# A change to a kernel

A Trainium2 kernel in raw Bass. Each change is traced through the code before it is run; then its result is given, and at the end why.

## The inputs

From the reference program:

~~~python
kernel_name = 'mk_adaln_ffn_d2_seqx_r4_6dad5e'
~~~

The reference program's inputs, by name, type and shape:

~~~text
x: float32 [8, 256, 1024]
itok_B_0_7: int32 [8]
itok_B_0_23: int32 [8]
L0_cond_W: float32 [1024, 1024]
L0_cond_Wr: float32 [8, 1024]
L0_cond_A: float32 [8, 16, 1024]
L0_cond_B: float32 [8, 1024, 16]
L0_ffn_route_w: float32 [8, 1024]
L0_ffn_A: float32 [8, 16, 1024]
L0_ffn_Bw: float32 [8, 1024, 16]
L1_cond_W: float32 [1024, 1024]
L1_cond_b: float32 [1024]
L1_cond_lora_As: float32 [32, 1024, 16]
L1_cond_lora_Bs: float32 [32, 16, 1024]
L1_ffn_W_base: float32 [1024, 1024]
L1_ffn_b_base: float32 [1024]
L1_ffn_W_router: float32 [8, 1024]
L1_ffn_A: float32 [8, 16, 1024]
L1_ffn_B: float32 [8, 1024, 16]
~~~

## The kernel

This version passes the check below. Parts that the changes do not touch are left out, as marked.

~~~python
from contextlib import ExitStack
import concourse.bass as bass
from concourse import mybir
P = 128
F32 = mybir.dt.float32
F32R = mybir.dt.float32r
U32 = mybir.dt.uint32
I32 = mybir.dt.int32
ALU = mybir.AluOpType
ACT = mybir.ActivationFunctionType
def adaln_ffn(nc, x, lang_ids, slot_ids, W0, Wr0, A0c, B0, route_w, A0f, Bw, W1, b1, lora_As, lora_Bs,
              Wb, b_base, W_router, A1, B1, out):
    NB, SEQ, D = x.shape
    T = NB * SEQ
    NT = T // P
    TPB = SEQ // P
    K = D // P
    E, R, _ = A0c.shape
    ER = E * R
    RC = E + ER
    C0C = ER + E + RC
    MC = RC + D
    MW = MC + R
    ZC = R + RC
    HALF = D // 2
    PART = MW // 3
    Y_OF = [(0, PART - ZC), (PART - ZC, PART), (2 * PART - ZC, PART)]
    LANG_BIAS = 5.0
    GROUPS = [(0, 3), (3, 3), (6, 2)]
# ... lines 30 to 32 left out
    fe_hi_dram = nc.dram_tensor("fe_hi_dram", (P + 1, MC), F32, kind="Internal").ap()
    fe_lo_dram = nc.dram_tensor("fe_lo_dram", (P + 1, MC), F32, kind="Internal").ap()
    b1_dram = nc.dram_tensor("b1_dram", (P, D), F32, kind="Internal").ap()
    x1_dram = nc.dram_tensor("x1_dram", (P, D), F32, kind="Internal").ap()
    ctx = ExitStack()
    with ctx:
        def sb(name, shape, dt=F32, where=None):
            return (where or ctx).enter_context(nc.sbuf_tensor(name, shape, dt))
        def sem(name):
            return ctx.enter_context(nc.semaphore(name))
# ... lines 43 to 50 left out
        ws_hi = [sb(f"ws_hi{i}", [P, D], F32R) for i in range(2)]
        ws_lo = [sb(f"ws_lo{i}", [P, D], F32R) for i in range(2)]
# ... lines 53 to 55 left out
        ids = sb("ids", [1, 2 * NB], I32)
# ... lines 57 to 63 left out
        hg, wh, wz = sb("hg", [P, ER]), sb("wh", [P, ER]), sb("wz", [P, ER])
# ... lines 65 to 67 left out
        def gate_tiles(n):
            return dict(lg=sb(f"lg{n}", [P, E]), mx=sb(f"mx{n}", [P, 8]), ix=sb(f"ix{n}", [P, 8], U32),
                        ixf=sb(f"ixf{n}", [P, 2]), ex=sb(f"ex{n}", [P, 1]), den=sb(f"den{n}", [P, 1]),
                        w=sb(f"w{n}", [P, 2]), ga=sb(f"ga{n}", [P, E]), gb=sb(f"gb{n}", [P, E]),
                        g=sb(f"g{n}", [P, E]))
        G0, G1, GT = gate_tiles("c"), gate_tiles("f"), gate_tiles("t")
        with ExitStack() as first:
            wraw = [sb(f"wraw{i}", [P, D], where=first) for i in (0, 1)] + wraw_late
            R0T = sb("R0T", [P, K, 2 * RC], F32R, first)
            R0Thi, R0Tlo = R0T[:, :, 0:RC], R0T[:, :, RC:2 * RC]
            a0f, a0c = sb("a0f", [P, D], where=first), sb("a0c", [P, D], where=first)
            routers = sb("routers", [E, 2, D], where=first)
            b0raw, bwraw = sb("b0raw", [P, D], where=first), sb("bwraw", [P, D], where=first)
            bw_j, b1_j = sb("bw_j", [P, D], where=first), sb("b1_j", [P, D], where=first)
            b0hi, b0lo = sb("b0hi", [P, D], F32R, first), sb("b0lo", [P, D], F32R, first)
            xin_first, x1_first = sb("xin_first", [P, D], where=first), sb("x1_first", [P, D], where=first)
            xT_first = [sb("xThi_first", [P, D], F32R, first), sb("xTlo_first", [P, D], F32R, first)]
        with ExitStack() as before_m:
            sb("below_b_acc", [P, (K - 1) * MW + R], where=before_m)
            b_acc = sb("b_acc", [P, MC], where=before_m)
        Mhi = sb("Mhi", [P, K, MW], F32R)
        Mlo = sb("Mlo", [P, K, MW], F32R)
        with ExitStack() as second:
            WbThi, WbTlo = sb("WbThi", [P, K, MC], F32R, second), sb("WbTlo", [P, K, MC], F32R, second)
        B1Thi, B1Tlo = ws_hi[0], ws_lo[0]
# ... lines 93 to 98 left out
        banks = ctx.enter_context(nc.psum_tensor("banks", [P, 8, 512], F32))
        pm = [banks[:, i, :] for i in range(3)]
        p0, pt = banks[:, 3, :], banks[:, 4, :]
        big = [banks[:, 5 + i, :] for i in range(3)]
        pt_h1, pt_hg, pt_wz, pt_wh = (pt[:, P * i:P * (i + 1)] for i in range(4))
# ... lines 104 to 107 left out
        ids_in, lang_in, brow_in, bbase_in = sem("ids_in"), sem("lang_in"), sem("brow_in"), sem("bbase_in")
        a0f_in, a0c_in, r0_in = sem("a0f_in"), sem("a0c_in"), sem("r0_in")
        b0_in, bw_in, b1_in = sem("b0_in"), sem("bw_in"), sem("b1_in")
        bw_j_ready, b1_j_ready, b1_stored = sem("bw_j_ready"), sem("b1_j_ready"), sem("b1_stored")
        x1_stored = sem("x1_stored")
        wr0_in, a1_in, r1_in, bs_in = (sem(n) for n in ("wr0_in", "a1_in", "r1_in", "bs_in"))
        x0_in = sem("x0_in")
        wraw_in = [sem(f"wraw_in{i}") for i in range(4)]
        unit_done, unit_hi, unit_lo = sem("unit_done"), sem("unit_hi"), sem("unit_lo")
# ... lines 117 to 120 left out
        fe_done, fe_hi, fe_lo, fe_stored = sem("fe_done"), sem("fe_hi"), sem("fe_lo"), sem("fe_stored")
        bcol_turned, bcol_ready, acc_step = sem("bcol_turned"), sem("bcol_ready"), sem("acc_step")
        bias_done, brow_hi, brow_lo = sem("bias_done"), sem("brow_hi"), sem("brow_lo")
        w1_hi, w1_lo = sem("w1_hi"), sem("w1_lo")
        m_done, m_hi, m_lo = sem("m_done"), sem("m_hi"), sem("m_lo")
# ... lines 126 to 134 left out
        hg_ready, thg_done, hgT_hi, hgT_lo = sem("hg_ready"), sem("thg_done"), sem("hgT_hi"), sem("hgT_lo")
        z0_done, wh_ready, twh_done = sem("z0_done"), sem("wh_ready"), sem("twh_done")
        whT_hi, whT_lo = sem("whT_hi"), sem("whT_lo")
        xl_done, x1_ready, tx1_done = sem("xl_done"), sem("x1_ready"), sem("tx1_done")
# ... lines 139 to 145 left out
        def rows(t, k):
            return t[:, k * P:(k + 1) * P]
        def turn_rc(a, router, thi, tlo, c0, split, waits, router_first):
            units = []
            for k0, n in GROUPS:
                moves = []
                for j in range(n):
                    ao, ro = (j * RC + E, j * RC) if router_first else (j * RC, j * RC + ER)
                    moves += [(ao, ER, split(a, k0 + j)), (ro, E, split(router, k0 + j))]
                dst = [t[:, k0:k0 + n, c0:c0 + RC] for t in (thi, tlo)]
                units.append((moves, dst, (n * RC, "p (k c) -> p k c", dict(k=n)), 1.0, waits))
            return units
        def strided(t, j):
            return t[:, j::K]
        def by_j(t):
            return t[:, :].rearrange("p (e j r) -> p j e r", e=E, j=K)
        def j_first(t):
            return t[:, :].rearrange("p (j e r) -> p j e r", e=E, j=K)
        def turn_b(src, thi, tlo, scale, waits):
            return [([(i * P, P, rows(src, j0 + i)) for i in range(4)],
                     [t[:, :].rearrange("p (o j) -> p o j", j=K)[:, :, j0:j0 + 4] for t in (thi, tlo)],
                     (512, "p (j o) -> p o j", dict(j=4)), scale, waits) for j0 in (0, 4)]
        units_r0 = turn_rc(a0f, routers[:, 1, :], R0Thi, R0Tlo, 0, strided, [(a0f_in, 16), (r0_in, 16)], True)
        units_a0 = turn_rc(a0c, routers[:, 0, :], C0hi, C0lo, 0, rows, [(a0c_in, 16), (wr0_in, 16)], False)
        units_bw = turn_b(bw_j, BwThi, BwTlo, 1.0, [(bw_j_ready, 1)])
        units_b1 = turn_b(wraw[2], B1Thi, B1Tlo, 2.0, [(wraw_in[2], 16 * 9)])
        units_wb = []
        for o in range(K):
            for k0 in (0, 4):
# ... lines 175 to 178 left out
        units_r1 = turn_rc(a0c, routers[:, 0, :], WbThi, WbTlo, 0, rows, [(a1_in, 16), (r1_in, 16)], True)
        units_bs = [([(i * P, P, rows(bwraw, k0 + i)) for i in range(4)],
                     [t[:, k0 * P:(k0 + 4) * P] for t in (ws_hi[1], ws_lo[1])],
                     (512, None, {}), 1.0, [(bs_in, 16 * NB)]) for k0 in (0, 4)]
        units_first = units_r0 + units_a0 + units_bw
        units_second = units_wb + units_r1 + units_bs
        NU1 = len(units_first)
        NU2 = NU1 + len(units_second)
        def unit_bank(q):
            return big[q % 3] if q < NU2 else (p0, pt)[q - NU2]
        def psum_of(q, unit):
            width, how, dims = unit[2]
            v = unit_bank(q)[:, 0:width]
            return v.rearrange(how, **dims) if how else v
        def split_of(hi, lo, k):
            return rows(hi, k), rows(lo, k)
        CHUNKS = [(0, 388), (388, 388), (776, MC - 776)]
        M_BANKS = [pm, big]
        c0_sums = [t[:, 0:4 * RC].rearrange("p (k c) -> p k c", k=4) for t in (a0f, x1_first)]
        XT_BANKS, XL_BANKS = big[1:3], big[0:2]
        XT_FIRST, XL_FIRST = pm[0:2], [pm[2], p0]
        X1T_BANKS = [big[2], big[0]]
        X1T_FIRST, XT_SECOND = [p0, pt], pm[1:3]
        def wait_earlier(eng, s, n):
            if not isinstance(n, int) or n > 0:
                eng.wait_ge(s, n)
        @block.sync
        def _(sp):
# ... lines 207 to 209 left out
            def load_b(raw, src, s):
                sp.dma_start(raw[:, :].rearrange("p (e c) -> p e c", e=E),
                             src.rearrange("e (p j) r -> p e (j r)", j=K)).then_inc(s, 16)
            for j in range(K):
                if j >= 4:
                    sp.wait_ge(w0_hi, j - 3)
                    sp.wait_ge(w0_lo, j - 3)
                sp.dma_start(wraw[j % 4][:, :], w0v[:, j, :]).then_inc(wraw_in[j % 4], 16)
                if j == 3:
                    sp.dma_start(routers[:, 0, :], Wr0).then_inc(wr0_in, 16)
                if j == 5:
                    load_b(b0raw, B0, b0_in)
            sp.dma_start(xin_first[:, :], xf[0:P, :]).then_inc(x0_in, 16)
            sp.dma_start(a0c[:, :], A0c.rearrange("e r d -> (e r) d")).then_inc(a0c_in, 16)
            load_b(bwraw, Bw, bw_in)
            sp.dma_start(brow[:, :], b1.rearrange("(k p) -> k p", k=K)).then_inc(brow_in, 16)
            for o in range(K):
                if o < 4:
                    sp.wait_ge(w0_hi, o + 5)
                    sp.wait_ge(w0_lo, o + 5)
                else:
                    sp.wait_ge(unit_done, NU1 + 2 * (o - 4) + 2)
                sp.dma_start(wraw[o % 4][:, :], Wb[o * P:(o + 1) * P, :]).then_inc(wraw_in[o % 4], 16)
                if o == 3:
                    sp.wait_ge(b0_lo, 1)
                    load_b(b0raw, B1, b1_in)
                    sp.wait_ge(unit_done, 6)
                    sp.dma_start(a0c[:, :], A1.rearrange("e r d -> (e r) d")).then_inc(a1_in, 16)
                    sp.dma_start(routers[:, 0, :], W_router).then_inc(r1_in, 16)
            sp.wait_ge(ids_in, 32)
            sp.wait_ge(bw_j_ready, 1)
            for b in range(NB):
                slot = sp.value_load(ids[0:1, NB + b:NB + b + 1], min_val=0, max_val=lora_Bs.shape[0] - 1)
                sp.dma_start(bwraw[b * R:(b + 1) * R, :],
                             lora_Bs[bass.ds(slot, 1), :, :].rearrange("s r d -> (s r) d")).then_inc(bs_in, 16)
            w1v = W1.rearrange("(m p) i -> p m i", p=P)
            for par in range(2):
                sp.wait_ge(unit_done, NU1 + 2 * (6 + par) + 2)
                sp.dma_start(wraw[2 + par][:, :].rearrange("p (m c) -> p m c", m=K),
                             w1v[:, :, par * P:(par + 1) * P]).then_inc(wraw_in[2 + par], 16)
            sp.wait_ge(b1_j_ready, 1)
            sp.dma_start(b1_dram, b1_j[:, :]).then_inc(b1_stored, 16)
            sp.wait_ge(x1_ready, 2)
            sp.dma_start(x1_dram, x1_first[:, :]).then_inc(x1_stored, 16)
            sp.wait_ge(fe_hi, 3)
            sp.wait_ge(fe_lo, 3)
            sp.dma_start(fe_hi_dram[0:P, :], Mhi[:, K - 1, R:MW].bitcast(F32)).then_inc(fe_stored, 16)
            sp.dma_start(fe_lo_dram[0:P, :], Mlo[:, K - 1, R:MW].bitcast(F32)).then_inc(fe_stored, 16)
            sp.wait_ge(acc_step, 1)
            sp.dma_start(b_acc[0:1, RC:MC], b_base.rearrange("(a o) -> a o", a=1)).then_inc(bbase_in, 16)
            with sp.Fori(0, K // 2 - 1) as i:
                for par in range(2):
                    sp.wait_ge(w1_hi, i * 2 + par + 1)
                    sp.wait_ge(w1_lo, i * 2 + par + 1)
                    sp.dma_start(wraw[2 + par][:, :].rearrange("p (m c) -> p m c", m=K),
                                 w1v[:, :, bass.ds((i * 2 + 2 + par) * P, P)]).then_inc(wraw_in[2 + par], 16)
            blocks = [(0, fe_hi_dram), (32, fe_lo_dram), (64, fe_hi_dram)]
            def load_e(b):
                for p, src in blocks:
                    sp.dma_start(Ebuf[p:p + R, :].bitcast(F32), src[bass.ds(b * R, R), 0:RC]).then_inc(e_in, 16)
            def load_f(b):
                for p, src in blocks:
                    sp.dma_start(Fbuf[p:p + R, :].bitcast(F32), src[bass.ds(b * R, R), RC:MC]).then_inc(f_in, 16)
            def load_as(b, guard):
                slot = sp.value_load(ids[0:1, bass.ds(NB + b, 1)], min_val=0, max_val=lora_As.shape[0] - 1)
                src = lora_As[bass.ds(slot, 1), :, :].rearrange("s (k p) r -> p (s k) r", p=P)
                if guard:
                    sp.wait_ge(as_hi, b)
                    sp.wait_ge(as_lo, b)
                sp.dma_start(asraw[:, :, :], src).then_inc(as_in, 16)
            def load_x(t, turn):
                sp.dma_start(xin[turn][:, :], xf[bass.ds(t * P, P), :]).then_inc(x_in[turn], 16)
            sp.wait_ge(w1_hi, K - 1)
            sp.wait_ge(w1_lo, K - 1)
            sp.wait_ge(b1_stored, 16)
            sp.dma_start(wraw[2][:, :], b1_dram).then_inc(wraw_in[2], 16)
            sp.wait_ge(w1_hi, K)
            sp.wait_ge(w1_lo, K)
            sp.wait_ge(x1_stored, 16)
            sp.dma_start(wraw[3][:, :], x1_dram).then_inc(wraw_in[3], 16)
            load_as(0, False)
# ... lines 291 to 326 left out
            for par in range(2):
                slot_dmas(NT - 2 + par, par, NB - 1, True, False)
            sp.wait_ge(y_out, 16 * (NT - 1 + len(Y_OF)))
        @block.gpsimd
        def _(gp):
            gp.memset(ident[:, :], 0.0).then_inc(gp_step, 1)
            gp.wait_ge(gp_step, 1)
            gp.affine_select(out=ident[:, :], in_=ident[:, :], compare_op=ALU.not_equal, fill=1.0,
                             base=0, pattern=[[-1, P]], channel_multiplier=1).then_inc(ident_ready, 1)
            gp.dma_start(ids[0:1, 0:NB], lang_ids.rearrange("(a b) -> a b", a=1)).then_inc(ids_in, 16)
            gp.dma_start(ids[0:1, NB:2 * NB], slot_ids.rearrange("(a b) -> a b", a=1)).then_inc(ids_in, 16)
            gp.dma_start(lang[:, :], lang_ids.rearrange("(a b) -> a b", a=1).broadcast_to([P, NB])).then_inc(lang_in, 16)
            gp.iota(iota[:, :], pattern=[[1, E]], base=0, channel_multiplier=0,
                    allow_small_or_imprecise_dtypes=True).then_inc(gp_step, 1)
            gp.memset(ones[:, :], 1.0).then_inc(gp_step, 1)
            gp.wait_ge(bw_in, 16)
            gp.tensor_copy(j_first(bw_j), by_j(bwraw)).then_inc(bw_j_ready, 1)
            gp.wait_ge(b1_in, 16)
            gp.tensor_copy(j_first(b1_j), by_j(b0raw)).then_inc(b1_j_ready, 1)
            gp.wait_ge(m_done, 3 * K)
            gp.memset(Fbuf[:, :].bitcast(F32), 0.0).then_inc(memsets_done, 1)
        @block.scalar
        def _(act):
            def copy_units(q0, units):
                for q, unit in enumerate(units, q0):
                    act.wait_ge(unit_done, q + 1)
                    act.activation(unit[1][0], psum_of(q, unit), ACT.Copy, scale=unit[3]).then_inc(unit_hi, 1)
            def hi_half(done, nth, dst, src, ready):
                act.wait_ge(done, nth)
                act.activation(dst, src, ACT.Copy).then_inc(ready, 1)
            copy_units(0, units_r0[0:1])
            for j in range(K):
                act.wait_ge(wraw_in[j % 4], 16 * (j // 4 + 1))
                if j >= 2:
                    act.wait_ge(w0_used, j - 1)
                act.activation(ws_hi[j % 2][:, :], wraw[j % 4][:, :], ACT.Copy).then_inc(w0_hi, 1)
                if j == 0:
                    copy_units(1, units_r0[1:3])
                if j == 6:
                    act.wait_ge(b0_in, 16)
                    act.activation(j_first(b0hi), by_j(b0raw), ACT.Copy).then_inc(b0_hi, 1)
            act.wait_ge(w0_used, K)
            for g in range(2):
# ... lines 370 to 378 left out
            def xT_part(t, xT, at=XT_BANKS):
                wait_earlier(act, p0_done, t)
                for h in range(2):
                    hi_half(tx_done, t * 2 + h + 1, xT[0][:, h * HALF:(h + 1) * HALF], at[h][:, :], xT_hi)
            def exp0(t):
                act.wait_ge(max0_ready, t + 1)
                act.activation(G0["ex"][:, :], G0["mx"][:, 0:1], ACT.Exp, bias=G0["mx"][:, 1:2], scale=-1.0)\
                   .then_inc(exp0_ready, 1)
            def exp1(t):
                act.wait_ge(max1_ready, t + 1)
                act.activation(G1["ex"][:, :], G1["mx"][:, 0:1], ACT.Exp, bias=G1["mx"][:, 1:2], scale=-1.0)\
                   .then_inc(exp1_ready, 1)
            def hgT_part(t):
                wait_earlier(act, z0_done, t)
                hi_half(thg_done, t + 1, hgThi[:, :], pt_hg, hgT_hi)
            def whT_part(t):
                wait_earlier(act, xl_done, t * 2)
                hi_half(twh_done, t + 1, whThi[:, :], pt_wh, whT_hi)
            def x1T_part(t, turn, at=X1T_BANKS):
                wait_earlier(act, main_done, t * 3 - 3)
                for h in range(2):
                    hi_half(tx1_done, t * 2 + h + 1, x1T[turn][0][:, h * HALF:(h + 1) * HALF],
                            at[h], x1T_hi)
            def hsT_part(t):
                wait_earlier(act, main_done, t * 3)
                hi_half(ths_done, t + 1, hsT[:, :], pt_h1[0:96, :], hsT_ready)
            def wzT_part(t):
                wait_earlier(act, main_done, t * 3)
                hi_half(twz_done, t + 1, wzThi[:, :], pt_wz, wzT_hi)
            def as_part(b):
                act.wait_ge(as_in, b * 16 + 16)
                wait_earlier(act, h1_done, b * 2)
                act.activation(Mhi[:, :, 0:R], asraw[:, :, :], ACT.Copy).then_inc(as_hi, 1)
            def wb_tiles(o0, o1):
                copy_units(NU1 + 2 * o0, units_wb[2 * o0:2 * o1])
            wb_tiles(0, 1)
            exp0(0)
            wb_tiles(1, 3)
            hgT_part(0)
            wb_tiles(3, 6)
            whT_part(0)
            wb_tiles(6, K)
            copy_units(NU1 + 2 * K, units_r1 + units_bs)
            act.wait_ge(wraw_in[2], 80)
            act.activation(ws_hi[0][:, :], wraw[2][:, :], ACT.Copy).then_inc(w1_hi, 1)
            act.wait_ge(x1_stored, 16)
            for c, (c0, n) in enumerate(CHUNKS):
                act.wait_ge(fe_done, c + 1)
                act.activation(Mhi[:, K - 1, R + c0:R + c0 + n], pm[c][:, 0:n], ACT.Copy, scale=2.0).then_inc(fe_hi, 1)
            act.wait_ge(wraw_in[3], 80)
            act.activation(ws_hi[1][:, :], wraw[3][:, :], ACT.Copy).then_inc(w1_hi, 1)
            act.wait_ge(fe_stored, 32)
            def keep_m(i, par, chunks=range(3)):
                for c in chunks:
                    c0, n = CHUNKS[c]
                    act.wait_ge(m_done, i * 6 + par * 3 + c + 1)
                    act.activation(Mhi[:, bass.ds(i * 2 + par, 1), R + c0:R + c0 + n],
                                   M_BANKS[par][c][:, 0:n].unsqueeze(1), ACT.Copy).then_inc(m_hi, 1)
            with act.Fori(0, K // 2 - 1) as i:
                for par in range(2):
                    keep_m(i, par)
                    act.wait_ge(wraw_in[2 + par], i * 16 + 16 * 6)
                    act.activation(ws_hi[par][:, :], wraw[2 + par][:, :], ACT.Copy).then_inc(w1_hi, 1)
            keep_m(K // 2 - 1, 0)
            copy_units(NU2, units_b1)
            as_part(0)
            for c, (c0, n) in enumerate(CHUNKS):
                act.wait_ge(bias_done, c + 1)
                act.activation(Mhi[0:1, K - 1, R + c0:R + c0 + n], pm[c][0:1, 0:n], ACT.Copy).then_inc(brow_hi, 1)
            act.wait_ge(fe_stored, 64)
            keep_m(K // 2 - 1, 1, (0, 1))
# ... lines 450 to 452 left out
            keep_m(K // 2 - 1, 1, (2,))
            def slot(m, par, b, has_a, has_n):
                if has_a:
                    exp0(m + 1)
# ... lines 457 to 476 left out
        def _(dve):
            def lo(out_, src, hi, scale=1.0):
                return dve.scalar_tensor_tensor(out=out_, in0=src, scalar=scale, in1=hi.bitcast(F32),
                                                op0=ALU.mult, op1=ALU.subtract)
            def lo_units(q0, units):
                for q, unit in enumerate(units, q0):
                    dve.wait_ge(unit_hi, q + 1)
                    lo(unit[1][1], psum_of(q, unit), unit[1][0], unit[3]).then_inc(unit_lo, 1)
# ... lines 485 to 523 left out
            def xT_part(t, xT, at=XT_BANKS):
                for h in range(2):
                    dve.wait_ge(xT_hi, t * 2 + h + 1)
                    s = slice(h * HALF, (h + 1) * HALF)
                    lo(xT[1][:, s], at[h][:, :], xT[0][:, s]).then_inc(xT_lo, 1)
            G_STEPS = 8
            def iota_there():
                dve.wait_ge(gp_step, 2)
            def spread(out_, h, g):
                return dve.tensor_tensor(out_.rearrange("p (e r) -> p e r", e=E), h.rearrange("p (e r) -> p e r", e=E),
                                         g[:, :].unsqueeze(2).broadcast_to([P, E, R]), ALU.mult)
            def gates0(t, b):
                dve.wait_ge(p0_done, t + 1)
                dve.tensor_tensor(G0["lg"][:, :], p0[:, ER:ER + E], bias[:, bass.ds(b * E, E)], ALU.add).then_inc(lg0_ready, 1)
                iota_there()
                dve.wait_ge(lg0_ready, t + 1)
                gates_from(G0, G0["lg"][:, :], t, g0_step, max0_ready, exp0_ready)
                wait_earlier(dve, thg_done, t)
                spread(hg[:, :], p0[:, 0:ER], G0["g"]).then_inc(hg_ready, 1)
            def gates_from(G, logits, t, step, max_ready, exp_ready, meanwhile=None):
                def at(n):
                    dve.wait_ge(step, t * G_STEPS + n)
# ... lines 546 to 567 left out
            def gates1(t, meanwhile):
                dve.wait_ge(z1_done, t + 1)
                dve.tensor_copy(G1["lg"][:, :], pm[0][:, R:R + E]).then_inc(lg1_ready, 1)
                iota_there()
                dve.wait_ge(lg1_ready, t + 1)
                gates_from(G1, G1["lg"][:, :], t, g1_step, max1_ready, exp1_ready, meanwhile)
                wait_earlier(dve, twz_done, t)
                spread(wz[:, :], pm[0][:, R + E:ZC], G1["g"]).then_inc(wz_ready, 1)
            def top1(t):
                TOP = 3
                def at(n):
                    dve.wait_ge(top_step, t * TOP + n)
                z = ER + E
                dve.wait_ge(z0_done, t + 1)
                dve.tensor_copy(GT["lg"][:, :], p0[:, z:z + E]).then_inc(lgt_ready, 1)
                iota_there()
                dve.wait_ge(lgt_ready, t + 1)
                dve.max(GT["mx"][:, :], GT["lg"][:, :]).then_inc(maxt_ready, 1)
                iota_there()
                dve.wait_ge(maxt_ready, t + 1)
                dve.max_index(GT["ix"][:, :], GT["mx"][:, :], GT["lg"][:, :]).then_inc(top_step, 1)
                at(1)
                dve.tensor_copy(GT["ixf"][:, :], GT["ix"][:, 0:2]).then_inc(top_step, 1)
                at(2)
                dve.tensor_scalar(GT["g"][:, :], iota[:, :], GT["ixf"][:, 0:1], GT["mx"][:, 0:1],
                                  ALU.is_equal, ALU.mult).then_inc(top_step, 1)
                at(3)
                wait_earlier(dve, twh_done, t)
                spread(wh[:, :], p0[:, z + E:C0C], GT["g"]).then_inc(wh_ready, 1)
            def hgT_part(t):
                dve.wait_ge(hgT_hi, t + 1)
                lo(hgTlo[:, :], pt_hg, hgThi[:, :]).then_inc(hgT_lo, 1)
            def whT_part(t):
                dve.wait_ge(whT_hi, t + 1)
                lo(whTlo[:, :], pt_wh, whThi[:, :]).then_inc(whT_lo, 1)
            def wzT_part(t):
                dve.wait_ge(wzT_hi, t + 1)
                lo(wzTlo[:, :], pt_wz, wzThi[:, :]).then_inc(wzT_lo, 1)
            def x1_part(t, dst, src, at=XL_BANKS):
                wait_earlier(dve, tx1_done, t * 2 - 2)
                for h in range(2):
                    dve.wait_ge(xl_done, t * 2 + h + 1)
                    s = slice(h * HALF, (h + 1) * HALF)
                    dve.tensor_tensor(dst[:, s], at[h][:, :], src[:, s], ALU.add).then_inc(x1_ready, 1)
            def x1T_part(t, turn, at=X1T_BANKS):
                for h in range(2):
                    dve.wait_ge(x1T_hi, t * 2 + h + 1)
                    s = slice(h * HALF, (h + 1) * HALF)
                    lo(x1T[turn][1][:, s], at[h][:, :], x1T[turn][0][:, s]).then_inc(x1T_lo, 1)
            def hs_part(t):
                dve.wait_ge(h1_done, t + 1)
                wait_earlier(dve, ths_done, t)
                dve.tensor_copy(hs[:, 0:64].rearrange("p (b c) -> p b c", b=2)[:, :, 0:R],
                                pm[0][:, 0:R].unsqueeze(1).broadcast_to([P, 2, R])).then_inc(hs_hi, 1)
                dve.wait_ge(hs_hi, t + 1)
                lo(hs[:, 64:64 + R], pm[0][:, 0:R], hs[:, 0:R]).then_inc(hs_ready, 1)
            def y_part(t, x1_rows, c):
                y0, n = Y_OF[c]
                dve.wait_ge(main_done, t * 3 + c + 1)
                if c == 0:
                    wait_earlier(dve, y_out, t * 16)
                dve.tensor_tensor(ybuf[:, y0:y0 + n], pm[c][:, PART - n:PART], x1_rows[:, y0:y0 + n], ALU.add)\
                   .then_inc(y_ready, 1)
            def as_part(b):
                dve.wait_ge(as_hi, b + 1)
                lo(Mlo[:, :, 0:R], asraw[:, :, :], Mhi[:, :, 0:R]).then_inc(as_lo, 1)
            def wb_tiles(o0, o1):
                lo_units(NU1 + 2 * o0, units_wb[2 * o0:2 * o1])
            dve.wait_ge(bias_step, 3 + NB)
            dve.wait_ge(bcol_turned, 1)
            dve.tensor_copy(bcol[:, :], pt[:, 0:K]).then_inc(bcol_ready, 1)
            wb_tiles(0, 1)
            gates0(0, 0)
            wb_tiles(1, 3)
            hgT_part(0)
            wb_tiles(3, 4)
            top1(0)
            wb_tiles(4, 6)
            whT_part(0)
            wb_tiles(6, 7)
            x1_part(0, x1_first, xin_first, XL_FIRST)
            wb_tiles(7, K)
            lo_units(NU1 + 2 * K, units_r1 + units_bs)
            dve.wait_ge(w1_hi, 1)
            lo(ws_lo[0][:, :], wraw[2][:, :], ws_hi[0][:, :]).then_inc(w1_lo, 1)
            for c, (c0, n) in enumerate(CHUNKS):
                dve.wait_ge(fe_hi, c + 1)
                lo(Mlo[:, K - 1, R + c0:R + c0 + n], pm[c][:, 0:n], Mhi[:, K - 1, R + c0:R + c0 + n], 2.0)\
                    .then_inc(fe_lo, 1)
            dve.wait_ge(w1_hi, 2)
            lo(ws_lo[1][:, :], wraw[3][:, :], ws_hi[1][:, :]).then_inc(w1_lo, 1)
            dve.wait_ge(fe_stored, 32)
            dve.memset(b_acc[:, :], 0.0).then_inc(acc_step, 1)
            dve.wait_ge(bcol_ready, 1)
            dve.wait_ge(bbase_in, 16)
            def b_times(k, nth):
                for n, t in enumerate((WbThi, WbTlo)):
                    dve.wait_ge(acc_step, nth * 2 + n + 1)
                    dve.scalar_tensor_tensor(out=b_acc[:, :].unsqueeze(1), in0=t[:, bass.ds(k, 1), :].bitcast(F32),
                                             scalar=bcol[:, bass.ds(k, 1)], in1=b_acc[:, :].unsqueeze(1),
                                             op0=ALU.mult, op1=ALU.add).then_inc(acc_step, 1)
            b_times(K - 2, 0)
            b_times(K - 1, 1)
            def keep_m(i, par, chunks=range(3)):
                for c in chunks:
                    c0, n = CHUNKS[c]
                    dve.wait_ge(m_hi, i * 6 + par * 3 + c + 1)
                    lo(Mlo[:, bass.ds(i * 2 + par, 1), R + c0:R + c0 + n], M_BANKS[par][c][:, 0:n].unsqueeze(1),
                       Mhi[:, bass.ds(i * 2 + par, 1), R + c0:R + c0 + n]).then_inc(m_lo, 1)
            with dve.Fori(0, K // 2 - 1) as i:
                for par in range(2):
# ... lines 679 to 723 left out
        def _(pe):
            def turn_units(q0, units):
                for q, unit in enumerate(units, q0):
                    for s, v in unit[4]:
                        pe.wait_ge(s, v)
                    if q >= 3:
                        pe.wait_ge(unit_lo, q - 2)
                    for col, width, src in unit[0]:
                        kp = src.shape[0]
                        ins = pe.transpose(unit_bank(q)[:, col:col + width], src, ident[0:kp, 0:kp])
                    ins.then_inc(unit_done, 1)
            def three(out_, l, r, start, stop, **kw):
                pe.matmul(out_, l[0], r[0], start=start, stop=False, **kw)
                pe.matmul(out_, l[0], r[1], start=False, stop=False, **kw)
                return pe.matmul(out_, l[1], r[0], start=False, stop=stop, **kw)
# ... lines 739 to 750 left out
            def turn_x(src, at):
                for h in range(2):
                    for k in range(4):
                        ins = pe.transpose(rows(at[h], k), rows(src, 4 * h + k), ident[:, :])
                    ins.then_inc(tx_done, 1)
# ... lines 756 to 767 left out
            def small0(t, xT):
                pe.wait_ge(xT_lo, t * 2 + 2)
                for k in range(K):
                    ins = three(p0[:, 0:C0C], split_of(xT[0], xT[1], k), (C0hi[:, k, :], C0lo[:, k, :]),
                                k == 0, k == K - 1, skip_group_check=True)
                ins.then_inc(p0_done, 1)
            def turn_small(s, nth, dst, src, done):
                pe.wait_ge(s, nth)
                pe.transpose(dst, src, ident[:, :]).then_inc(done, 1)
            def add_lora0(t):
                pe.wait_ge(hgT_lo, t + 1)
                three(p0[:, ER + E:C0C], (hgThi[:, :], hgTlo[:, :]), (D0hi[:, :], D0lo[:, :]), False, True,
                      skip_group_check=True).then_inc(z0_done, 1)
            def ffn0(t, guard, at=XL_BANKS):
                pe.wait_ge(whT_lo, t + 1)
                for h in range(2):
                    if guard:
                        if h == 0:
                            pe.wait_ge(x1T_lo, t * 2)
                        else:
                            pe.wait_ge(xT_lo, t * 2 + 1)
                    s = slice(h * HALF, (h + 1) * HALF)
                    three(at[h][:, :], (whThi[:, :], whTlo[:, :]), (BwThi[:, s], BwTlo[:, s]), True, True)\
                        .then_inc(xl_done, 1)
            def turn_x1(t, src):
                for h in range(2):
                    if h == 0:
                        pe.wait_ge(xT_lo, t * 2 + 2)
                        pe.wait_ge(x1_ready, t * 2 + 1)
                    else:
                        pe.wait_ge(x1_ready, t * 2 + 2)
                    for k in range(4):
                        ins = pe.transpose(rows(big[2 - 2 * h], k), rows(src, 4 * h + k), ident[:, :])
                    ins.then_inc(tx1_done, 1)
            def turn_x_main(t, turn, nth):
                pe.wait_ge(x_in[turn], nth * 16)
                for h in range(2):
                    if h == 0:
                        pe.wait_ge(x1_ready, t * 2)
                    else:
                        pe.wait_ge(x1T_lo, t * 2 - 1)
                    for k in range(4):
                        ins = pe.transpose(rows(big[1 + h], k), rows(xin[turn], 4 * h + k), ident[:, :])
                    ins.then_inc(tx_done, 1)
            def wb_tiles(o0, o1):
                turn_units(NU1 + 2 * o0, units_wb[2 * o0:2 * o1])
            wb_tiles(0, 1)
            pe.wait_ge(c0_lo, 2)
            pe.wait_ge(d0w_lo, 1)
            small0(0, xT_first)
            wb_tiles(1, 3)
            turn_small(hg_ready, 1, pt_hg, hg[:, :], thg_done)
            wb_tiles(3, 4)
            add_lora0(0)
            wb_tiles(4, 6)
            turn_small(wh_ready, 1, pt_wh, wh[:, :], twh_done)
            wb_tiles(6, 7)
            ffn0(0, False, XL_FIRST)
            wb_tiles(7, K)
            turn_units(NU1 + 2 * K, units_r1 + units_bs)
            pe.wait_ge(unit_lo, NU2)
            pe.wait_ge(x1_ready, 2)
            for c, (c0, n) in enumerate(CHUNKS):
                for k in range(K):
                    ins = three(pm[c][:, 0:n], split_of(ws_hi[1], ws_lo[1], k),
                                (WbThi[:, k, c0:c0 + n], WbTlo[:, k, c0:c0 + n]), k == 0, k == K - 1)
                ins.then_inc(fe_done, 1)
            def m_chunk(i, par, c):
                c0, n = CHUNKS[c]
                for k in range(K):
                    ins = three(M_BANKS[par][c][:, 0:n], split_of(ws_hi[par], ws_lo[par], k),
                                (WbThi[:, k, c0:c0 + n], WbTlo[:, k, c0:c0 + n]), k == 0, k == K - 1)
                ins.then_inc(m_done, 1)
            for par in range(2):
                pe.wait_ge(w1_lo, par + 1)
                for c in range(3):
                    if par == 0:
                        pe.wait_ge(fe_lo, c + 1)
                    m_chunk(0, par, c)
            with pe.Fori(1, K // 2 - 1) as i:
                for par in range(2):
                    pe.wait_ge(w1_lo, i * 2 + par + 1)
                    for c in range(3):
                        pe.wait_ge(m_lo, i * 6 + par * 3 + c - 5)
                        m_chunk(i, par, c)
            pe.wait_ge(w1_lo, K - 1)
            for c in range(3):
                pe.wait_ge(m_lo, 3 * (K - 3) + c + 1 - 3)
                m_chunk(K // 2 - 1, 0, c)
            turn_units(NU2, units_b1)
            pe.wait_ge(w1_lo, K)
            pe.wait_ge(m_lo, 3 * (K - 2))
            m_chunk(K // 2 - 1, 1, 0)
# ... lines 861 to 863 left out
            for c, (c0, n) in enumerate(CHUNKS):
                pe.matmul(pm[c][:, 0:n], ones[:, :], b_acc[:, c0:c0 + n], start=True, stop=True).then_inc(bias_done, 1)
            m_chunk(K // 2 - 1, 1, 1)
            pe.wait_ge(wraw_in[3], 16 * 9)
            pe.wait_ge(unit_lo, NU2 + 2)
            for h in range(2):
                for k in range(4):
                    ins = pe.transpose(rows(X1T_FIRST[h], k), rows(wraw[3], 4 * h + k), ident[:, :])
                ins.then_inc(tx1_done, 1)
            m_chunk(K // 2 - 1, 1, 2)
            pe.wait_ge(x_in[1], 16)
# ... lines 875 to 877 left out
            pe.wait_ge(bias_step, 3)
            def slot(m, par, b, has_a, has_n, first=False):
                a, n = m + 1, m + 2
                xa = x1T[par]
                late = 3 if first else 0
                def main(s0, s1):
                    for step in range(s0, s1):
                        c, k = step // K, step % K
                        s = slice(c * PART, (c + 1) * PART)
                        if first and step == K // 2:
                            pe.wait_ge(x1T_lo, 2)
                        if first and step == 2 * K:
                            pe.wait_ge(m_lo, 3 * K)
                        ins = three(pm[c][:, 0:PART], split_of(xa[0], xa[1], k), (Mhi[:, k, s], Mlo[:, k, s]),
                                    k == 0, c == 0 and k == K - 1, skip_group_check=True)
                        if step == K - 1:
                            ins.then_inc(h1_done, 1)
                def lora(c):
                    y0, n = Y_OF[c]
                    y, s = pm[c][:, PART - n:PART], slice(y0, y0 + n)
                    three(y, (wzThi[:, :], wzTlo[:, :]), (B1Thi[:, s], B1Tlo[:, s]), False, False,
                          skip_group_check=True)
                    pe.matmul(y, hsT[:, :], Fbuf[:, s], start=False, stop=True, skip_group_check=True)\
                      .then_inc(main_done, 1)
# ... lines 902 to 948 left out
            def turn_small_hs(m):
                pe.wait_ge(hs_ready, m + 1)
                pe.transpose(pt_h1[0:96, :], hs[:, :].bitcast(F32), ident[:, :]).then_inc(ths_done, 1)
# ... lines 952 to 958 left out
_INS = ['x', 'itok_B_0_7', 'itok_B_0_23', 'L0_cond_W', 'L0_cond_Wr', 'L0_cond_A', 'L0_cond_B', 'L0_ffn_route_w',
        'L0_ffn_A', 'L0_ffn_Bw', 'L1_cond_W', 'L1_cond_b', 'L1_cond_lora_As', 'L1_cond_lora_Bs', 'L1_ffn_W_base',
        'L1_ffn_b_base', 'L1_ffn_W_router', 'L1_ffn_A', 'L1_ffn_B']
def kernel(**inputs):
# ... lines 963 to 968 left out
    for name in _INS:
        a = _np.ascontiguousarray(inputs[name])
        arrays[f"in_{name}_dram"] = a
        args.append(nc.dram_tensor(f"in_{name}_dram", a.shape, _mybir.dt.from_np(a.dtype), kind="ExternalInput").ap())
    out = nc.dram_tensor("out_dram", inputs["x"].shape, F32, kind="ExternalOutput").ap()
# ... lines 974 to 977 left out
~~~

## The check

Each version is built for the chip and then run in the instruction-level simulator with its race detector on. The run must end, and the outputs must be finite and agree with the reference within bounds. A version can fail by a data race, a semaphore race, a deadlock, NaN or inf, wrong values, a read of memory that it has not written, or a refusal by the build. The simulator fills memory that was never written with NaN and refuses most reads of bytes that still belong to an earlier tile. The race detector takes semaphore waits and drains, with what follows from them, as order. Queue order serves between TensorE's matmuls and transposes, except in the row-tile case below; on another engine it does not order a compute instruction's write after an earlier compute instruction's read, whatever the distance. It also counts as data races, when nothing orders them, two engines on one PSUM bank and 32-partition quadrant, reads included; two matmuls from different row tiles of one tiling mode into one bank and quadrant; and two Pool instructions in which different Q7 cores both read or both write the same 16 partitions, the cores being counted from each operand's start partition. A wait on an engine's compute instruction covers its earlier compute instructions. Most reads of SBUF or PSUM bytes last written under another tensor's name are refused, padding included.

## Change 1, to the kernel above

~~~diff
--- before.py
+++ after.py
@@ -75,12 +75,12 @@
             wraw = [sb(f"wraw{i}", [P, D], where=first) for i in (0, 1)] + wraw_late
             R0T = sb("R0T", [P, K, 2 * RC], F32R, first)
             R0Thi, R0Tlo = R0T[:, :, 0:RC], R0T[:, :, RC:2 * RC]
+            xin_first, x1_first = sb("xin_first", [P, D], where=first), sb("x1_first", [P, D], where=first)
             a0f, a0c = sb("a0f", [P, D], where=first), sb("a0c", [P, D], where=first)
             routers = sb("routers", [E, 2, D], where=first)
             b0raw, bwraw = sb("b0raw", [P, D], where=first), sb("bwraw", [P, D], where=first)
             bw_j, b1_j = sb("bw_j", [P, D], where=first), sb("b1_j", [P, D], where=first)
             b0hi, b0lo = sb("b0hi", [P, D], F32R, first), sb("b0lo", [P, D], F32R, first)
-            xin_first, x1_first = sb("xin_first", [P, D], where=first), sb("x1_first", [P, D], where=first)
             xT_first = [sb("xThi_first", [P, D], F32R, first), sb("xTlo_first", [P, D], F32R, first)]
         with ExitStack() as before_m:
             sb("below_b_acc", [P, (K - 1) * MW + R], where=before_m)
@@ -168,7 +168,7 @@
         units_r0 = turn_rc(a0f, routers[:, 1, :], R0Thi, R0Tlo, 0, strided, [(a0f_in, 16), (r0_in, 16)], True)
         units_a0 = turn_rc(a0c, routers[:, 0, :], C0hi, C0lo, 0, rows, [(a0c_in, 16), (wr0_in, 16)], False)
         units_bw = turn_b(bw_j, BwThi, BwTlo, 1.0, [(bw_j_ready, 1)])
-        units_b1 = turn_b(wraw[2], B1Thi, B1Tlo, 2.0, [(wraw_in[2], 16 * 9)])
+        units_b1 = turn_b(wraw[2], B1Thi, B1Tlo, 2.0, [(wraw_in[2], 16 * 8)])
         units_wb = []
         for o in range(K):
             for k0 in (0, 4):
@@ -181,9 +181,13 @@
                      [t[:, k0 * P:(k0 + 4) * P] for t in (ws_hi[1], ws_lo[1])],
                      (512, None, {}), 1.0, [(bs_in, 16 * NB)]) for k0 in (0, 4)]
         units_first = units_r0 + units_a0 + units_bw
-        units_second = units_wb + units_r1 + units_bs
+        WB0 = 2
+        units_second = units_wb[:2 * WB0] + units_r1 + units_bs + units_wb[2 * WB0:]
         NU1 = len(units_first)
         NU2 = NU1 + len(units_second)
+        NEF = NU1 + 2 * WB0 + len(units_r1) + len(units_bs)
+        def wb_turned(o):
+            return (NU1 if o < WB0 else NEF - 2 * WB0) + 2 * o + 2
         def unit_bank(q):
             return big[q % 3] if q < NU2 else (p0, pt)[q - NU2]
         def psum_of(q, unit):
@@ -196,7 +200,7 @@
         M_BANKS = [pm, big]
         c0_sums = [t[:, 0:4 * RC].rearrange("p (k c) -> p k c", k=4) for t in (a0f, x1_first)]
         XT_BANKS, XL_BANKS = big[1:3], big[0:2]
-        XT_FIRST, XL_FIRST = pm[0:2], [pm[2], p0]
+        XT_FIRST, XL_FIRST = pm[0:2], [p0, pt]
         X1T_BANKS = [big[2], big[0]]
         X1T_FIRST, XT_SECOND = [p0, pt], pm[1:3]
         def wait_earlier(eng, s, n):
@@ -228,7 +232,7 @@
                     sp.wait_ge(w0_hi, o + 5)
                     sp.wait_ge(w0_lo, o + 5)
                 else:
-                    sp.wait_ge(unit_done, NU1 + 2 * (o - 4) + 2)
+                    sp.wait_ge(unit_done, wb_turned(o - 4))
                 sp.dma_start(wraw[o % 4][:, :], Wb[o * P:(o + 1) * P, :]).then_inc(wraw_in[o % 4], 16)
                 if o == 3:
                     sp.wait_ge(b0_lo, 1)
@@ -237,16 +241,13 @@
                     sp.dma_start(a0c[:, :], A1.rearrange("e r d -> (e r) d")).then_inc(a1_in, 16)
                     sp.dma_start(routers[:, 0, :], W_router).then_inc(r1_in, 16)
             sp.wait_ge(ids_in, 32)
-            sp.wait_ge(bw_j_ready, 1)
-            for b in range(NB):
-                slot = sp.value_load(ids[0:1, NB + b:NB + b + 1], min_val=0, max_val=lora_Bs.shape[0] - 1)
-                sp.dma_start(bwraw[b * R:(b + 1) * R, :],
-                             lora_Bs[bass.ds(slot, 1), :, :].rearrange("s r d -> (s r) d")).then_inc(bs_in, 16)
             w1v = W1.rearrange("(m p) i -> p m i", p=P)
-            for par in range(2):
-                sp.wait_ge(unit_done, NU1 + 2 * (6 + par) + 2)
-                sp.dma_start(wraw[2 + par][:, :].rearrange("p (m c) -> p m c", m=K),
-                             w1v[:, :, par * P:(par + 1) * P]).then_inc(wraw_in[2 + par], 16)
+            def load_w1(tile, buffer):
+                sp.dma_start(wraw[buffer][:, :].rearrange("p (m c) -> p m c", m=K),
+                             w1v[:, :, bass.ds(tile * P, P)]).then_inc(wraw_in[buffer], 16)
+            for n in range(4):
+                sp.wait_ge(unit_done, wb_turned(4 + n))
+                load_w1(n, n)
             sp.wait_ge(b1_j_ready, 1)
             sp.dma_start(b1_dram, b1_j[:, :]).then_inc(b1_stored, 16)
             sp.wait_ge(x1_ready, 2)
@@ -257,12 +258,11 @@
             sp.dma_start(fe_lo_dram[0:P, :], Mlo[:, K - 1, R:MW].bitcast(F32)).then_inc(fe_stored, 16)
             sp.wait_ge(acc_step, 1)
             sp.dma_start(b_acc[0:1, RC:MC], b_base.rearrange("(a o) -> a o", a=1)).then_inc(bbase_in, 16)
-            with sp.Fori(0, K // 2 - 1) as i:
+            with sp.Fori(2, K // 2) as i:
                 for par in range(2):
-                    sp.wait_ge(w1_hi, i * 2 + par + 1)
-                    sp.wait_ge(w1_lo, i * 2 + par + 1)
-                    sp.dma_start(wraw[2 + par][:, :].rearrange("p (m c) -> p m c", m=K),
-                                 w1v[:, :, bass.ds((i * 2 + 2 + par) * P, P)]).then_inc(wraw_in[2 + par], 16)
+                    sp.wait_ge(w1_hi, i * 2 + par - 1)
+                    sp.wait_ge(w1_lo, i * 2 + par - 1)
+                    load_w1(i * 2 + par, 2 + par)
             blocks = [(0, fe_hi_dram), (32, fe_lo_dram), (64, fe_hi_dram)]
             def load_e(b):
                 for p, src in blocks:
@@ -341,6 +341,12 @@
             gp.memset(ones[:, :], 1.0).then_inc(gp_step, 1)
             gp.wait_ge(bw_in, 16)
             gp.tensor_copy(j_first(bw_j), by_j(bwraw)).then_inc(bw_j_ready, 1)
+            gp.wait_ge(ids_in, 32)
+            gp.wait_ge(bw_j_ready, 1)
+            for b in range(NB):
+                slot = gp.value_load(ids[0:1, NB + b:NB + b + 1], min_val=0, max_val=lora_Bs.shape[0] - 1)
+                gp.dma_start(bwraw[b * R:(b + 1) * R, :],
+                             lora_Bs[bass.ds(slot, 1), :, :].rearrange("s r d -> (s r) d")).then_inc(bs_in, 16)
             gp.wait_ge(b1_in, 16)
             gp.tensor_copy(j_first(b1_j), by_j(b0raw)).then_inc(b1_j_ready, 1)
             gp.wait_ge(m_done, 3 * K)
@@ -409,24 +415,26 @@
                 act.wait_ge(as_in, b * 16 + 16)
                 wait_earlier(act, h1_done, b * 2)
                 act.activation(Mhi[:, :, 0:R], asraw[:, :, :], ACT.Copy).then_inc(as_hi, 1)
-            def wb_tiles(o0, o1):
-                copy_units(NU1 + 2 * o0, units_wb[2 * o0:2 * o1])
-            wb_tiles(0, 1)
-            exp0(0)
-            wb_tiles(1, 3)
-            hgT_part(0)
-            wb_tiles(3, 6)
-            whT_part(0)
-            wb_tiles(6, K)
-            copy_units(NU1 + 2 * K, units_r1 + units_bs)
-            act.wait_ge(wraw_in[2], 80)
-            act.activation(ws_hi[0][:, :], wraw[2][:, :], ACT.Copy).then_inc(w1_hi, 1)
-            act.wait_ge(x1_stored, 16)
-            for c, (c0, n) in enumerate(CHUNKS):
+            def keep_fe(c):
+                c0, n = CHUNKS[c]
                 act.wait_ge(fe_done, c + 1)
                 act.activation(Mhi[:, K - 1, R + c0:R + c0 + n], pm[c][:, 0:n], ACT.Copy, scale=2.0).then_inc(fe_hi, 1)
-            act.wait_ge(wraw_in[3], 80)
-            act.activation(ws_hi[1][:, :], wraw[3][:, :], ACT.Copy).then_inc(w1_hi, 1)
+            copy_units(NU1, units_second[:NEF - NU1])
+            exp0(0)
+            copy_units(NEF, units_second[NEF - NU1:NEF - NU1 + 4])
+            hgT_part(0)
+            copy_units(NEF + 4, units_second[NEF - NU1 + 4:NEF - NU1 + 8])
+            keep_fe(0)
+            copy_units(NEF + 8, units_second[NEF - NU1 + 8:])
+            whT_part(0)
+            act.wait_ge(wraw_in[0], 80)
+            act.activation(ws_hi[0][:, :], wraw[0][:, :], ACT.Copy).then_inc(w1_hi, 1)
+            keep_fe(1)
+            keep_fe(2)
+            act.wait_ge(wraw_in[1], 80)
+            act.activation(ws_hi[1][:, :], wraw[1][:, :], ACT.Copy).then_inc(w1_hi, 1)
+            act.wait_ge(b1_stored, 16)
+            act.wait_ge(x1_stored, 16)
             act.wait_ge(fe_stored, 32)
             def keep_m(i, par, chunks=range(3)):
                 for c in chunks:
@@ -437,7 +445,7 @@
             with act.Fori(0, K // 2 - 1) as i:
                 for par in range(2):
                     keep_m(i, par)
-                    act.wait_ge(wraw_in[2 + par], i * 16 + 16 * 6)
+                    act.wait_ge(wraw_in[2 + par], i * 16 + 16 * 5)
                     act.activation(ws_hi[par][:, :], wraw[2 + par][:, :], ACT.Copy).then_inc(w1_hi, 1)
             keep_m(K // 2 - 1, 0)
             copy_units(NU2, units_b1)
@@ -631,31 +639,30 @@
             def as_part(b):
                 dve.wait_ge(as_hi, b + 1)
                 lo(Mlo[:, :, 0:R], asraw[:, :, :], Mhi[:, :, 0:R]).then_inc(as_lo, 1)
-            def wb_tiles(o0, o1):
-                lo_units(NU1 + 2 * o0, units_wb[2 * o0:2 * o1])
+            def keep_fe(c):
+                c0, n = CHUNKS[c]
+                dve.wait_ge(fe_hi, c + 1)
+                lo(Mlo[:, K - 1, R + c0:R + c0 + n], pm[c][:, 0:n], Mhi[:, K - 1, R + c0:R + c0 + n], 2.0)\
+                    .then_inc(fe_lo, 1)
             dve.wait_ge(bias_step, 3 + NB)
             dve.wait_ge(bcol_turned, 1)
             dve.tensor_copy(bcol[:, :], pt[:, 0:K]).then_inc(bcol_ready, 1)
-            wb_tiles(0, 1)
+            lo_units(NU1, units_second[:NEF - NU1])
             gates0(0, 0)
-            wb_tiles(1, 3)
+            lo_units(NEF, units_second[NEF - NU1:NEF - NU1 + 4])
             hgT_part(0)
-            wb_tiles(3, 4)
+            lo_units(NEF + 4, units_second[NEF - NU1 + 4:NEF - NU1 + 8])
+            keep_fe(0)
             top1(0)
-            wb_tiles(4, 6)
+            lo_units(NEF + 8, units_second[NEF - NU1 + 8:])
             whT_part(0)
-            wb_tiles(6, 7)
+            dve.wait_ge(w1_hi, 1)
+            lo(ws_lo[0][:, :], wraw[0][:, :], ws_hi[0][:, :]).then_inc(w1_lo, 1)
+            keep_fe(1)
             x1_part(0, x1_first, xin_first, XL_FIRST)
-            wb_tiles(7, K)
-            lo_units(NU1 + 2 * K, units_r1 + units_bs)
-            dve.wait_ge(w1_hi, 1)
-            lo(ws_lo[0][:, :], wraw[2][:, :], ws_hi[0][:, :]).then_inc(w1_lo, 1)
-            for c, (c0, n) in enumerate(CHUNKS):
-                dve.wait_ge(fe_hi, c + 1)
-                lo(Mlo[:, K - 1, R + c0:R + c0 + n], pm[c][:, 0:n], Mhi[:, K - 1, R + c0:R + c0 + n], 2.0)\
-                    .then_inc(fe_lo, 1)
+            keep_fe(2)
             dve.wait_ge(w1_hi, 2)
-            lo(ws_lo[1][:, :], wraw[3][:, :], ws_hi[1][:, :]).then_inc(w1_lo, 1)
+            lo(ws_lo[1][:, :], wraw[1][:, :], ws_hi[1][:, :]).then_inc(w1_lo, 1)
             dve.wait_ge(fe_stored, 32)
             dve.memset(b_acc[:, :], 0.0).then_inc(acc_step, 1)
             dve.wait_ge(bcol_ready, 1)
@@ -809,29 +816,32 @@
                     for k in range(4):
                         ins = pe.transpose(rows(big[1 + h], k), rows(xin[turn], 4 * h + k), ident[:, :])
                     ins.then_inc(tx_done, 1)
-            def wb_tiles(o0, o1):
-                turn_units(NU1 + 2 * o0, units_wb[2 * o0:2 * o1])
-            wb_tiles(0, 1)
+            def fe_steps(s0, s1):
+                for step in range(s0, s1):
+                    c, k = step // K, step % K
+                    c0, n = CHUNKS[c]
+                    ins = three(pm[c][:, 0:n], split_of(ws_hi[1], ws_lo[1], k),
+                                (WbThi[:, k, c0:c0 + n], WbTlo[:, k, c0:c0 + n]), k == 0, k == K - 1)
+                    if k == K - 1:
+                        ins.then_inc(fe_done, 1)
+            turn_units(NU1, units_second[:NEF - NU1])
             pe.wait_ge(c0_lo, 2)
             pe.wait_ge(d0w_lo, 1)
             small0(0, xT_first)
-            wb_tiles(1, 3)
-            turn_small(hg_ready, 1, pt_hg, hg[:, :], thg_done)
-            wb_tiles(3, 4)
-            add_lora0(0)
-            wb_tiles(4, 6)
+            pe.wait_ge(unit_lo, NEF)
+            for n, unit in enumerate(units_second[NEF - NU1:]):
+                if n == 4:
+                    turn_small(hg_ready, 1, pt_hg, hg[:, :], thg_done)
+                if n == 8:
+                    pe.wait_ge(unit_lo, wb_turned(4))
+                    add_lora0(0)
+                turn_units(NEF + n, [unit])
+                fe_steps(n, n + 1)
             turn_small(wh_ready, 1, pt_wh, wh[:, :], twh_done)
-            wb_tiles(6, 7)
+            fe_steps(12, 2 * K)
             ffn0(0, False, XL_FIRST)
-            wb_tiles(7, K)
-            turn_units(NU1 + 2 * K, units_r1 + units_bs)
             pe.wait_ge(unit_lo, NU2)
-            pe.wait_ge(x1_ready, 2)
-            for c, (c0, n) in enumerate(CHUNKS):
-                for k in range(K):
-                    ins = three(pm[c][:, 0:n], split_of(ws_hi[1], ws_lo[1], k),
-                                (WbThi[:, k, c0:c0 + n], WbTlo[:, k, c0:c0 + n]), k == 0, k == K - 1)
-                ins.then_inc(fe_done, 1)
+            fe_steps(2 * K, 3 * K)
             def m_chunk(i, par, c):
                 c0, n = CHUNKS[c]
                 for k in range(K):
@@ -864,7 +874,7 @@
             for c, (c0, n) in enumerate(CHUNKS):
                 pe.matmul(pm[c][:, 0:n], ones[:, :], b_acc[:, c0:c0 + n], start=True, stop=True).then_inc(bias_done, 1)
             m_chunk(K // 2 - 1, 1, 1)
-            pe.wait_ge(wraw_in[3], 16 * 9)
+            pe.wait_ge(wraw_in[3], 16 * 8)
             pe.wait_ge(unit_lo, NU2 + 2)
             for h in range(2):
                 for k in range(4):
~~~

### Trace

1. The hunks in order.
 - `xin_first, x1_first` are allocated earlier in `first`; every tile from `a0f` to `b0lo` moves up by 2·D·4 bytes.
 - `units_b1` waits for `wraw_in[2]` at 128 instead of 144.
 - `units_second` becomes Wb tiles 0-1, r1, bs, Wb tiles 2-7; `NEF` and `wb_turned` are added.
 - `XL_FIRST` goes from `[pm[2], p0]` to `[p0, pt]` (banks 3, 4).
 - SP: Wb reload waits use `wb_turned`; lora_Bs loads leave; W1 tiles 0-3 go to `wraw[0..3]`; the loop runs i=2,3.
 - Pool: lora_Bs loads arrive, on the software queue.
 - ACT, DVE, PE: new order, `keep_fe`, `fe_steps`.
 - `wraw_in[3]` is awaited at 128.

2. Sizes. D = K·P and `turn_b` covers j0 in (0, 4), so K=8, D=1024. `GROUPS` has three entries, so r1 has 3 units and bs 2. `units_wb` has 16 (two per o). NU1 = 3+3+2 = 8. NEF = 8+4+3+2 = 17; NU2 = 8+21 = 29. `wb_turned(0)`=10, (1)=12, (2)=13+4+2=19, (7)=29. Tile 2's units have q=17,18, so 19 is right.

3. `wraw_in` counts. Buffer 2 receives W0 j=2,6 (32), Wb o=2,6 (64), W1 tile 2 (80), then loop i=2 (tile 4: 96), i=3 (tile 6: 112), b1_dram (128). The new 16·8 agrees. Buffer 3 likewise: tiles 3, 5, 7, then x1 at 128. Buffers 0 and 1 reach 80 with W1 tiles 0, 1. ACT's loop at i=0 waits for 80 in `wraw[2]` (tile 2), i=1 for 96 (tile 4), i=2 for 112 (tile 6). The DVE loop is partly left out, but it shows no count in the diff and reads `wraw[2 + par]`.

4. SP loop waits. For i=2, par=0: `w1_hi` ≥ 3, the third split, which is tile 2 in `wraw[2]`. par=1: 4, tile 3. i=3: 5 and 6. Both engines have finished with the old tile before the reload. Before `b1_dram` into `wraw[2]`, `w1_hi` ≥ 7 covers tile 6.

5. Does the Wb reload wait cover the overwritten tile? o=4 overwrites `wraw[0]` after `unit_done` 10, covering tile 0's transposes. o=6 waits for 19, covering tile 2. W1 tile n waits for `wb_turned(4+n)` = 23, 25, 27, 29. Each is the last reader (PE) of that buffer.

6. Could the reload order deadlock? PE needs r1 at q=12..14: `a1_in` and `r1_in`, issued by SP at o==3 after `b0_lo` 1 and `unit_done` 6. SP reaches o=3 on `w0_hi` 8. Nothing there needs q≥12. The bs units wait for `bs_in` 16·NB, from Pool after `bw_j_ready`. Pool reaches this before `b1_in`. Tile 4 waits on SP at `unit_done` 10, met. No cycle.

7. bwraw WAR. The Pool DMA overwrites `bwraw` after `bw_j_ready` ≥ 1, the only prior reader. `ids` is written by two DMAs on Pool's own queue; the new `ids_in` 32 wait covers both before `value_load`. Pool still waits before `b1_in`, so `b1_j` follows. The loads are plain F32 copies from DRAM, legal on SWDGE. Does `bw_j_ready` keep other semaphores exclusive? `bs_in` is now only incremented by Pool, as before only by SP.

8. bs destinations. Their splits write `ws_hi[1]`, `ws_lo[1]` at q=15,16, formerly at the end. W0 used `ws_hi[1]` last at j=7; ACT waits for `w0_used` K before. For DVE's lo, `unit_hi` comes after ACT passed `w0_used` K, so `ws_lo` is covered. `fe_steps` reads them after `unit_lo` ≥ 17. W1 tile 0 uses `ws_hi[0]`, free. W1 tile 1 overwrites `ws_hi[1]` after `keep_fe(2)`, which waits `fe_done` 3; DVE then waits `w1_hi` 2.

9. WbT slices. `fe_steps(n, n+1)` for n=0..7 is chunk 0 with k=n, reading `WbThi[:, k, 0:388]` for all columns up to 388. RC columns come from r1 (router first), the rest from Wb. Lines 175 to 178 hold the Wb unit destinations and are left out. If tile o with k0 gives destination `WbT[:, k0:k0+4, RC+o*P : ...]`, as o indexes output rows of Wb, then columns RC to MC for tile o. Chunk 0's 388 columns cover RC + about 3 tiles: MC = RC+1024, and 776+ (MC-776) ≤ 388 gives RC ≤ 140. Chunk 0 needs tiles through column 387-RC of Wb, chunk 1 through 775-RC, chunk 2 through 1023. With small RC, say 40, chunk 0 needs tiles 0, 1, 2.

10. So is tile 2 there when step 0 runs? PE waits `unit_lo` 17 before the loop, which covers tiles 0 and 1 only. In the loop at n=0, `turn_units(17, [unit])` waits `unit_lo` 15, then `fe_steps(0,1)` reads columns 0..387. Tiles 0 and 1 plus RC reach column RC+256. Covering 388 needs RC ≥ 132.

11. RC = E+ER. The bound from `turn_rc`: units of 3·RC ≤ 512 columns, so RC ≤ 170. `hg` is [P, ER] and is transposed whole by `turn_small` into `pt_hg`, a 128-wide slice with the full `ident`, with `hg[:, :]` as the source; `hgThi` is filled from all of `pt_hg`. `by_j` views D columns as e, j, r, so E·K·R = D = 1024, hence ER = 128. RC = 128+E, and E ≥ 4 gives RC ≥ 132. The chunks: 388 = 132+256 exactly, 776 = 132+644. With E=4, R=32, chunk 0 is RC plus tiles 0, 1, matching `WB0 = 2`. MC = 1156, chunk 2 is 380 wide. The suspicion of step 10 closes.

12. Chunk 1: columns 388..775, Wb rows 256..643, tiles 2, 3, 4 and 4 columns of tile 5 (640 to 643). Steps 8..15. Step 8 (n=8) runs after `unit_lo` ≥ `wb_turned(4)` = 23 and `turn_units(25, ..)`, which waits `unit_lo` 23. Tile 5 is units q=23,24, needing `unit_lo` 24 for k 0..3 and 25 for k 4..7. n=8 is q=25. Step 8 is k=0, reading `WbThi[:, 0, 388:776]`, including four columns of tile 5 written by unit 23 (k0=0), complete at `unit_lo` 24. The wait for q=25 is `unit_lo` ≥ 23: units up to index 22. Not covered at n=8 if tile rows are contiguous by o.

13. Could the Wb mapping differ? `Wb[o*P:(o+1)*P, :]` is output rows o·128..; the bias row `b_base` sits in `b_acc[0:1, RC:MC]` in plain o order, and x1 adds to y in plain column order through `Y_OF`. So the product's columns RC onward are in natural output order. `Y_OF` must be contiguous: PART = MW/3 = (1156+32)/3 = 396; ZC = 164. The slices start at 0 with length 232, at 232 with 396, at 628 with 396, totalling 1024. Columns are contiguous in M, so tile 5 begins at RC+640 = 772 < 776.

14. The other order to test: does any wait at n=8 give `unit_lo` 24 indirectly? PE before step 8: `add_lora0` waits `hgT_lo` 1, on DVE after unit index 20. `turn_units(25)` waits `unit_lo` 23. q=25 has unit waits on `wraw_in[2]` (tile 6, 64), issued at `unit_done` 19. None reaches 24. ACT and DVE queues give unit 23's lo after PE's transposes at q=23 (n=6), which precede step 8 in PE order, but nothing waits. Step 9 (k=1) waits `unit_lo` 24 through q=26, after step 8.

15. Step 8 with k=0: three reads of `WbThi[:, 0, 388:776]` and `WbTlo`; unit 23 writes k0=0..3 for columns 772..899. The read of columns 772..775 at k=0 is unordered against ACT's and DVE's writes. Is it possibly covered by DVE order: `top1(0)` comes after unit 24 on DVE and waits `z0_done` from `add_lora0`, so gives PE nothing. Steps 12 to 15 (k=4..7, unit 24) run after `wh_ready`, which DVE issues after unit 24, so those close.

16. Remaining checks. `p0` as `XL_FIRST[0]`: `ffn0` follows `whT_lo`, after `top1` read p0. `pt` as the second bank: `pt_wh` was read by ACT and DVE before `whT_lo`, and `bcol` earlier. `pm[0]`, `pm[1]` held the x transposes; `small0` waits `xT_lo` 2. The `first` overlay: tiles moved under `second` and `Mhi` cannot be placed exactly, since lines 43 to 67 are left out.

17. Weighing. Step 12's read has only a count of 23 where 24 units are needed. On timing, unit 23's transposes end two units before step 8, so it may have landed, but the detector follows waits. The address overlay of step 16 is a second place of the same kind. The forecast is a data race on `WbThi`/`WbTlo` columns 772 to 775 between PE and ACT/DVE.

Verdict before the run: it fails with a data race (chance of passing: 16 in 100).

### Result

The version failed with a data race.

~~~text
RaceCondition: Single-core race (core 0)
WRITE(Mhi) without proper synchronization with prior op READ(wraw1) which is DVE instruction #92, but this WRITE is only synchronized with DVE instructions through #91.
Prior Instruction I-1065 : DVE TensorScalarPtr wait:S[w1_hi]>=2 out=[dt.float32r@ws_lo1_set:[[1024, 128], [1, 1024]]] in=[dt.float32@wraw1_set:[[1024, 128], [1, 1024]], 1, dt.float32@ws_hi1_set:[[1024, 128], [1, 1024]]] op0=AluOpType.mult reverse0=False op1=AluOpType.subtract reverse1=False apply_transpose=False is_tensor_scalar_addr=False is_scalar_tensor_tensor=True is_tensor_tensor_scan=False negate_second_output=False  update:S[w1_lo]++1
Current Instruction I-619 : ACT Activation out=[dt.float32r@Mhi_set:R[Activation_tmp_617][[9408, 128], [1, 384]]] in=[dt.float32@banks_set+1024:[[4096, 128], [1, 384]], 0, 1, 0] func=ActivationFunctionType.Copy  update:S[m_hi]++1
~~~

## Trying a fix

I-619 is ACT's `keep_m` in its first pass: 384 columns of `pm[2]`, so c=2 and MC=1160. I-1065 is DVE's low split of W1 tile 1, which reads `wraw[1]`. Mhi likely starts where `wraw[0]` did; block 0's chunk 2 then covers bytes 3168 to 4704, and `wraw[1]` begins at 4096. The write follows `m_done` 3, and PE waited only for `w1_lo` 1 and `fe_lo` 3, which is #91; the split is #92. `load_w1(n, n)` set this off by putting W1 into overlaid buffers. ACT must see `w1_lo` 2 before its first such write; that also covers its own read of `wraw[1]`. A wait in ACT leaves PE's matmuls unheld. Block 0's earlier chunks meet only `wraw[0]`, covered by `w1_lo` 1; block 1 follows PE's `w1_lo` 2.

~~~diff
--- before.py
+++ after.py
@@ -434,4 +434,5 @@
             act.wait_ge(wraw_in[1], 80)
             act.activation(ws_hi[1][:, :], wraw[1][:, :], ACT.Copy).then_inc(w1_hi, 1)
+            act.wait_ge(w1_lo, 2)
             act.wait_ge(b1_stored, 16)
             act.wait_ge(x1_stored, 16)
~~~

DVE's second split needs only ACT's `w1_hi` 2, already issued, and its earlier work, so the wait adds no cycle. DVE's third `w1_lo` increment follows later ACT work, so the count is safe. MC=1160 gives RC=136; chunk 1 ends at Wb row 640, so tile 5 is not read and `wb_turned(4)` suffices. The remaining risk is another overlay or a left-out count in the DVE loop. Chance of passing: 88 in 100.

The patched version passed the check.

The pass confirms that `w1_lo` 2 closes the race, and the check found no other fault behind it; the patched version was not run on a chip. The placement under `Mhi` stays an inference. The patch cures, and W1 keeps its four buffers. ACT's copies of chunks 0 and 1 now also wait for a split that only chunk 2 needs. "ACT must see" is too narrow: a PE wait for `w1_lo` 2 before `m_chunk(0, 0, 2)` would also serve.

## Why change 1 failed

The rule is stated under "The check": between two engines an order needs waits or drains, and a wait on an engine's compute instruction covers its earlier compute instructions, not its later ones. Before the change W1 tiles 0 and 1 lay in `wraw[2]` and `wraw[3]`, taken from `wraw_late` and not allocated in `first`. A chip could be harmed: its engines are unsynchronized without semaphores (the Trainium skill, architecture page), so a late DVE read could take M values as W1.

The trace in hindsight. The outcome was forecast from a wrong cause: the `WbThi` race of steps 12 to 15 and 17 does not exist. Step 11, "With E=4, R=32": the message's stride and column count give E=8, R=16, RC=136, MC=1160 and a last chunk of 384, not 380. Step 13, "PART = MW/3 = (1156+32)/3 = 396; ZC = 164": 392 and 152; tile 5 begins at 776, not 772. Step 12, "4 columns of tile 5": chunk 1 is Wb rows 252 to 639, ending with tile 4, which `unit_lo` 23 covers. The patched version keeps that wait and passes. Step 16, "cannot be placed exactly": the printed order already puts `wraw[0]` and `wraw[1]` first in `first`, the likely place of `Mhi`. Step 9, "RC + about 3 tiles": 388 less 136 leaves 252 columns, under two tiles, and its "776+ (MC-776) ≤ 388" can only mean MC-776 ≤ 388. Step 8 saw the DVE wait for `w1_hi` 2 but never asked who overwrites `wraw[1]` afterwards.

To carry over. When a load moves into a tile of a closed scope, list its last readers on every engine and find, for the later tile's first write over those bytes, an order, by waits or drains, that covers each one.
